# A change to a kernel

A Trainium2 kernel in Tile for eight cores. Each change is traced through the code before it is run; then its result is given, and at the end why.

## The inputs

From the reference program:

~~~python
kernel_name = 'mk_decoder_preln_d1_seqx_r8_2ab441'
~~~

The reference program's inputs, by name, type and shape, before any split over the cores:

~~~text
x: bfloat16 [4, 256, 128]
ctx_1024: bfloat16 [4, 256, 128]
L0_attn_W_qkv: bfloat16 [3072, 128]
L0_attn_b_qkv: bfloat16 [3072]
L0_attn_W_o: bfloat16 [128, 1024]
L0_attn_b_o: bfloat16 [128]
L0_xattn_Wq: bfloat16 [128, 128]
L0_xattn_bq: bfloat16 [128]
L0_xattn_Wk: bfloat16 [128, 128]
L0_xattn_bk: bfloat16 [128]
L0_xattn_Wv: bfloat16 [128, 128]
L0_xattn_bv: bfloat16 [128]
L0_xattn_Wo: bfloat16 [128, 128]
L0_xattn_bo: bfloat16 [128]
L0_ffn_Wr: bfloat16 [128, 8]
L0_ffn_br: bfloat16 [8]
L0_ffn_W1: bfloat16 [8, 128, 512]
L0_ffn_b1: bfloat16 [8, 512]
L0_ffn_W2: bfloat16 [8, 512, 128]
L0_ffn_b2: bfloat16 [8, 128]
~~~

## The kernel

This version passes the check below.

~~~python
import concourse.tile as tile, concourse.bass as bass
from concourse import mybir
from concourse.replica_groups import get_cc_xor_peer_info
BF = mybir.dt.bfloat16
F32 = mybir.dt.float32
A = mybir.ActivationFunctionType
AX = mybir.AxisListType
ALU = mybir.AluOpType
EPS_RMS = 1.1920929e-07
EPS_LN = 1e-05
ET = mybir.EngineType
I32 = mybir.dt.int32
DEN_LO, DEN_HI = 1.0e-18, 1.0e18
def input_shard_spec():
    return {
        "x": (("core_a", "core_b"), None, None),
        "ctx_1024": (("core_a", "core_b"), None, None),
        "L0_attn_W_qkv": ("hbm", None),
        "L0_attn_b_qkv": ("hbm",),
        "L0_attn_W_o": (None, "hbm"),
    }
def kernel(tc, ins, outs):
    nc = tc.nc
    out = outs[0]
    G = [list(range(8))]
    PE, DVE, ACT, POOL, SP = nc.tensor, nc.vector, nc.scalar, nc.gpsimd, nc.sync
    with tc.sbuf_pool(name="sb", bufs=1) as sb, tc.psum_pool(name="pp", bufs=7) as pp, tc.psum_pool(name="pw", bufs=1) as pw, \
            tc.manual_schedule(engines={ET.PE, ET.DVE, ET.Activation, ET.Pool, ET.SP}):
        def S(name, shape, dt=BF):
            return sb.tile(shape, dt, name=name)
        def bank():
            return pp.tile([128, 512], F32, name="bank")
        def bankb():
            return pp.tile([128, 1024], BF, name="bankb", tag="bank")
        def row(ap):
            return ap.rearrange("(o n) -> o n", o=1)
        def col(ap):
            return ap.rearrange("(p o) -> p o", o=1)
        def perm(w):
            return w.rearrange("p (j q d) -> p q j d", j=4, q=4)
        def permd(w):
            return w.rearrange("p (q j d) -> p q j d", j=4, q=4)
        xt = S("xt", [128, 2, 128])
        wqkv = [S(f"wqkv{i}", [128, 2, 3, 128]) for i in range(2)]
        bq4 = S("bq4", [128, 128, 3])
        ctx = S("ctx", [128, 2, 128])
        wo = S("wo", [128, 4, 128])
        xw = {n: S("x" + n, [128, 128]) for n in ("Wk", "Wv", "Wq", "Wo")}
        xbc = {"bv": S("xbv", [128, 1]), "bq": S("xbq", [1, 128]), "bk": S("xbk", [1, 128])}
        brow = S("brow", [128, 2, 128])
        oneb = S("oneb", [128, 256])
        xbo = S("xbo", [1, 128])
        xo = S("xo", [128, 128])
        bo = S("bo", [128, 128])
        wr = S("wr", [128, 8])
        br = S("br", [128, 8])
        b1c = S("b1c", [128, 128])
        b2 = S("b2", [128, 128])
        wn = S("wn", [128, 8], F32)
        wnb = S("wnb", [128, 128])
        w1 = S("w1", [128, 8, 512])
        w2 = S("w2", [128, 8, 4, 128])
        zb = S("zb", [128, 512])
        DVE.memset(zb[:], 0.0)
        POOL.memset(bq4[:], 0.0)
        POOL.memset(b2[:], 0.0)
        POOL.memset(br[:], 0.0)
        SP.dma_start(out=xt[:], in_=ins["x"][0].rearrange("(b p) d -> p b d", p=128))
        for i in range(2):
            SP.dma_start(out=wqkv[i][:], in_=ins["L0_attn_W_qkv"].rearrange("(i g p c) d -> i p g c d", i=2, p=128, c=3)[i])
        ACT.dma_start(out=bq4[0:4], in_=ins["L0_attn_b_qkv"].rearrange("(g p c) -> g p c", p=128, c=3))
        ACT.preload_act_table_set("natural_log_exp_and_others")
        ACT.dma_start(out=xbc["bk"][:], in_=row(ins["L0_xattn_bk"]))
        SP.dma_start(out=ctx[:], in_=ins["ctx_1024"][0].rearrange("(b p) d -> p b d", p=128))
        SP.dma_start(out=xw["Wk"][:], in_=ins["L0_xattn_Wk"][:, :])
        SP.dma_start(out=wo[:], in_=ins["L0_attn_W_o"].rearrange("o (g p) -> o g p", p=128))
        SP.dma_start(out=xw["Wv"][:], in_=ins["L0_xattn_Wv"][:, :])
        SP.dma_start(out=b1c[:, 0:32].rearrange("p (e c) -> p e c", c=4), in_=ins["L0_ffn_b1"].rearrange("e (p c) -> p e c", c=4))
        pid = SP.partition_id()
        SP.dma_start(out=xo[:], in_=ins["x"][0].rearrange("(p t) d -> p t d", t=2)[:, bass.ds(pid % 2, 1), :].rearrange("p t d -> p (t d)"))
        SP.dma_start(out=bo[:], in_=ins["L0_attn_b_o"][:].partition_broadcast(128))
        SP.dma_start(out=xw["Wq"][:], in_=ins["L0_xattn_Wq"][:, :])
        SP.dma_start(out=xbc["bq"][:], in_=row(ins["L0_xattn_bq"]))
        SP.dma_start(out=xbc["bv"][:], in_=col(ins["L0_xattn_bv"]))
        SP.dma_start(out=xbo[:], in_=row(ins["L0_xattn_bo"]))
        SP.dma_start(out=xw["Wo"][:], in_=ins["L0_xattn_Wo"][:, :])
        SP.dma_start(out=b2[0:8], in_=ins["L0_ffn_b2"][:, :])
        SP.dma_start(out=wr[:], in_=ins["L0_ffn_Wr"][:, :])
        SP.dma_start(out=br[0:1], in_=row(ins["L0_ffn_br"]))
        scratch = pw.tile([128, 512], F32, name="scratch")
        def warm(n, cols=512):
            for _ in range(n):
                PE.matmul(scratch[:, 0:cols], lhsT=zb[:, 0:128], rhs=zb[:, 0:cols], start=True, stop=True)
        mk0 = S("mk0", [128, 2, 256])
        DVE.memset(mk0[:], 0.0)
        epsr = S("epsr", [128, 2], F32)
        POOL.memset(epsr[:, 0:1], EPS_RMS * EPS_LN)
        POOL.memset(epsr[:, 1:2], EPS_LN)
        idf = S("idf", [128, 128], F32)
        POOL.memset(idf[:], 0.0)
        POOL.affine_select(out=idf[:], in_=idf[:], compare_op=ALU.not_equal, fill=1.0, base=0, pattern=[[-1, 128]], channel_multiplier=1)
        idb = S("idb", [128, 128])
        POOL.affine_select(out=mk0[:, :, 0:128], in_=mk0[:, :, 0:128], compare_op=ALU.is_ge, fill=-1.0e30, base=0, pattern=[[0, 2], [1, 128]], channel_multiplier=-1)
        onec = S("onec", [128, 1], F32)
        DVE.memset(onec[:], 1.0)
        ones = S("ones", [1, 128])
        DVE.memset(ones[:], 1.0)
        onesf = S("onesf", [1, 128], F32)
        DVE.memset(onesf[:], 1.0)
        Vp = S("Vp", [128, 2, 4, 160])
        onep = S("onep", [128, 160])
        DVE.memset(onep[:], 0.0)
        DVE.memset(onep[:].rearrange("p (j w) -> p j w", w=40)[:, :, 0:8], 1.0)
        DVE.tensor_copy(idb[:], idf[:])
        pidv = DVE.partition_id()
        POOL.memset(b1c[:, 32:128], 0.0)
        POOL.memset(Vp[:], 0.0)
        POOL.memset(wnb[:], 0.0)
        allr = S("allr", [1, 1], F32)
        POOL.memset(allr[:], 128.0 * 128)
        hm = S("hm", [128, 16], F32)
        POOL.memset(hm[:], 1.0)
        POOL.affine_select(out=hm[:], in_=hm[:], compare_op=ALU.is_ge, fill=0.0, base=0, pattern=[[-8, 16]], channel_multiplier=1)
        POOL.affine_select(out=hm[:], in_=hm[:], compare_op=ALU.is_ge, fill=0.0, base=7, pattern=[[8, 16]], channel_multiplier=-1)
        hm4 = S("hm4", [128, 4], F32)
        Wkp = S("Wkp", [128, 128])
        Wqp = S("Wqp", [128, 128], F32)
        cen = S("cen", [128, 128], F32)
        Wqc = S("Wqc", [128, 128], F32)
        xb = S("xb", [128, 128], F32)
        def check_rows(d, name):
            n = d.shape[-1]
            c1 = S(name + "c", [128, n], F32)
            c2 = S(name + "d", [128, n], F32)
            cnt = S(name + "n", [128, 1], F32)
            DVE.tensor_scalar(c1[:], d, DEN_LO, None, op0=ALU.is_ge)
            DVE.scalar_tensor_tensor(c2[:], d, DEN_HI, c1[:], op0=ALU.is_le, op1=ALU.mult, accum_out=cnt[:])
            return cnt
        def outside(d, name):
            n = d.shape[-1]
            c1 = S(name + "c", [128, n], F32)
            c2 = S(name + "d", [128, n], F32)
            POOL.tensor_scalar(c1[:], d, DEN_LO, DEN_HI, op0=ALU.max, op1=ALU.min)
            POOL.tensor_tensor(c2[:], c1[:], d, op=ALU.subtract)
            return c2
        def check_sum(cnt, p=None):
            p = p or bank()
            PE.matmul(p[:, 0:1], lhsT=cnt[:].to_broadcast([128, 128]), rhs=onec[:], start=True, stop=True)
            return p
        def check_flag(p, n, name):
            fl = S(name, [1, 1], I32)
            DVE.tensor_scalar(fl[:], p[0:1, 0:1], 128.0 * n - 0.5, None, op0=ALU.is_lt)
            return fl
        def count_flag(p, n, name):
            fl = S(name, [1, 1], I32)
            ACT.activation(fl[:], p[0:1, 0:1], A.Relu, bias=allr[:], scale=-1.0)
            return fl
        def load_flag(fl):
            return nc.values_load(fl[0:1, 0:1], engines=(ET.Activation, ET.PE, ET.DVE), min_val=0, max_val=128 * 128,
                                  skip_runtime_bounds_check_because="the flag is the result of a comparison")
        def rstd(mv, name, rms):
            r = S(name, list(mv.shape[:-1]) + [1], F32)
            ACT.activation(r[:], mv[..., 1:2], A.Ln, bias=epsr[:, 0:1] if rms else epsr[:, 1:2], scale=(1.0 + EPS_RMS) if rms else 1.0)
            ACT.activation(r[:], r[:], A.Exp, scale=-0.5)
            return r
        warm(2)
        st = S("st", [128, 2, 6], F32)
        mv = S("mv", [128, 2, 2], F32)
        for b in range(2):
            DVE.bn_stats(st[:, b, :], xt[:, b, :])
        for b in range(2):
            DVE.bn_aggr(mv[:, b, :], st[:, b, :])
        xm = S("xm", [128, 2, 128], F32)
        DVE.tensor_tensor(xm[:], xt[:], mv[:, :, 0:1].to_broadcast([128, 2, 128]), op=ALU.subtract)
        rs = rstd(mv, "rs", True)
        DVE.reduce_sum(hm4[:], hm[:].rearrange("p (a j) -> p j a", j=4), axis=AX.X)
        nt = S("nt", [128, 2, 128])
        DVE.tensor_tensor(nt[:], xm[:], rs[:].to_broadcast([128, 2, 128]), op=ALU.mult)
        POOL.memset(brow[:], 0.0)
        POOL.memset(oneb[:], 1.0)
        POOL.tensor_scalar(cen[:], idf[:], -1.0 / 128, None, op0=ALU.add)
        POOL.tensor_copy(permd(brow[0:1, 1]), perm(xbc["bk"][:]))
        POOL.tensor_copy(permd(Wkp[:]), perm(xw["Wk"][:]))
        POOL.dma_start(out=w1[:], in_=ins["L0_ffn_W1"].rearrange("e d h -> d e h"))
        POOL.tensor_add(xb[:], xo[:], bo[:])
        UH = [(0, 2), (1, 3), (4, 6), (5, 7), (0, 2, 4, 6), (1, 3, 5, 7)]
        UN = [256, 256, 256, 256, 128, 128]
        St = [None] * 6
        def smask(u):
            St[u] = bank()
            if u in (2, 3):
                PE.matmul(St[u][:].rearrange("p (a b) -> p a b", a=2)[:, :, 0:128], lhsT=idb[:], rhs=mk0[:, :, 0:128], start=True, stop=False)
                return
            rhs = mk0[:].rearrange("p a b -> p (a b)") if u < 4 else mk0[:, 0:1, 0:128].to_broadcast([128, 4, 128])
            PE.matmul(St[u][:], lhsT=idb[:], rhs=rhs, start=True, stop=False)
        WT = [S(f"WT{c}", [128, 4, 128]) for c in range(3)]
        def wtrans(c, gs=range(4), p=None, at=0):
            p = p or bankb()
            for i, g in enumerate(gs):
                PE.transpose(p[:, at + i * 128 : at + (i + 1) * 128], wqkv[g // 2][:, g % 2, c, :], idb[:])
            return p
        def flat(t):
            return t[:].rearrange("p a b -> p (a b)")
        qkp = {}
        qkT = {(c, i): S(f"qkT{c}{i}", [128, 2, 256]) for c in range(2) for i in range(2)}
        bcol = S("bcol", [128, 2, 4], F32)
        def proj(c, i):
            qkp[c, i] = bank()
            for a in range(2):
                PE.matmul(qkp[c, i][:, a * 256 : (a + 1) * 256], lhsT=WT[c][:, 2 * i + a, :], rhs=nT[:], start=True, stop=True)
        def qkevac(eng, c, i, sl=slice(0, 256)):
            src = qkp[c, i][:].rearrange("p (a b) -> p a b", a=2)[:, :, sl]
            dst = qkT[c, i][:, :, sl]
            if eng is ACT:
                for a in range(2):
                    ACT.activation(dst[:, a], src[:, a], A.Identity, bias=bcol[:, c, 2 * i + a : 2 * i + a + 1])
            else:
                DVE.tensor_tensor(dst, src, bcol[:, c, 2 * i : 2 * i + 2].unsqueeze(2).to_broadcast(list(dst.shape)), op=ALU.add)
        def smm(*us):
            for i in range(len(UH[us[0]])):
                for u in us:
                    h, n = UH[u][i], UN[u]
                    g, r = h // 2, slice(64 * (h % 2), 64 * (h % 2) + 64)
                    kb = 0 if u < 4 else 1
                    lhsT = qkT[1, g // 2][r, g % 2, kb * 128 : (kb + 1) * 128]
                    for a, b in ((0, 128), (128, 256)) if u in (2, 3) else ((0, n),):
                        PE.matmul(St[u][:, i * n + a : i * n + b], lhsT=lhsT, rhs=qkT[0, g // 2][r, g % 2, kb * 128 + a : kb * 128 + b],
                                  start=False, stop=(b == n and i == len(UH[u]) - 1))
        Eu = [S(f"E{u}", [128, len(UH[u]), UN[u]]) for u in range(6)]
        dens = S("dens", [128, 16], F32)
        UO = [0, 2, 4, 6, 8, 12]
        den = [dens[:, UO[u] : UO[u] + len(UH[u])] for u in range(6)]
        vs = [S(f"vs{u}", [128, len(UH[u]), 64]) for u in range(6)]
        def sexp(u, acc):
            n = UN[u]
            if acc:
                for i in range(len(UH[u])):
                    ACT.activation(Eu[u][:, i, :], St[u][:, i * n : (i + 1) * n], A.Exp, accum_out=dens[:, UO[u] + i : UO[u] + i + 1])
            else:
                ACT.activation(flat(Eu[u]), St[u][:], A.Exp)
        pv = [None, None]
        rec = S("rec", [128, 16], F32)
        def vrec(a, b):
            DVE.reciprocal(rec[:, a:b], dens[:, a:b])
        def vscale(u):
            n = len(UH[u])
            h0 = UH[u][0]
            src = pv[0 if u < 4 else 1][:].rearrange("p (h d) -> p h d", d=64)[:, h0 : h0 + 2 * n - 1 : 2, :]
            DVE.tensor_tensor(vs[u][:], src, rec[:, UO[u] : UO[u] + n].unsqueeze(2).to_broadcast([128, n, 64]), op=ALU.mult)
        smask(0)
        smask(1)
        warm(2)
        pwa = wtrans(0, (0, 1))
        wtrans(1, (0, 1), pwa, 256)
        for c in range(2):
            PE.matmul(scratch[:, 4 * c : 4 * c + 4], lhsT=bq4[:, :, c], rhs=idb[:, 0:4], start=True, stop=True)
        ACT.copy(flat(WT[0])[:, 0:256], pwa[:, 0:256])
        ACT.copy(flat(WT[1])[:, 0:256], pwa[:, 256:512])
        ACT.copy(bcol[:].rearrange("p a b -> p (a b)"), scratch[:, 0:8])
        pwb = wtrans(0, (2, 3))
        wtrans(1, (2, 3), pwb, 256)
        pT = bankb()
        for b in range(2):
            PE.transpose(pT[:, b * 128 : (b + 1) * 128], nt[:, b, :], idb[:])
        nT = S("nT", [128, 256])
        DVE.tensor_copy(nT[:], pT[:, 0:256])
        ACT.copy(flat(WT[0])[:, 256:512], pwb[:, 0:256])
        ACT.copy(flat(WT[1])[:, 256:512], pwb[:, 256:512])
        K0, K1 = slice(0, 128), slice(128, 256)
        proj(0, 0)
        proj(1, 0)
        qkevac(ACT, 0, 0)
        qkevac(DVE, 1, 0, K0)
        proj(0, 1)
        proj(1, 1)
        pw2 = wtrans(2)
        smm(0, 1)
        sexp(0, True)
        sexp(1, False)
        qkevac(DVE, 0, 1)
        qkevac(DVE, 1, 1, K0)
        smask(2)
        smask(3)
        DVE.tensor_copy(flat(WT[2]), pw2[:, 0:512])
        def pvmm(kb):
            pv[kb] = bank()
            for g in range(4):
                PE.matmul(pv[kb][:, g * 128 : (g + 1) * 128], lhsT=idb[:, g : g + 1].to_broadcast([128, 128]), rhs=bq4[:, :, 2], start=(g == 0), stop=False)
            PE.matmul(pv[kb][:], lhsT=nT[:, kb * 128 : (kb + 1) * 128], rhs=flat(WT[2]), start=False, stop=True)
        smm(2, 3)
        sexp(2, True)
        sexp(3, True)
        pc = bankb()
        for b in range(2):
            PE.transpose(pc[:, b * 128 : (b + 1) * 128], ctx[:, b, :], idb[:])
        qkevac(DVE, 1, 0, K1)
        qkevac(DVE, 1, 1, K1)
        cT = S("cT", [128, 256])
        DVE.tensor_copy(cT[:], pc[:, 0:256])
        pvmm(0)
        smask(4)
        smask(5)
        smm(4, 5)
        sexp(4, False)
        sexp(5, True)
        pk = scratch
        PE.matmul(pk[:, 0:256], lhsT=brow[:, 1], rhs=oneb[:], start=True, stop=False)
        PE.matmul(pk[:, 0:256], lhsT=Wkp[:], rhs=cT[:], start=False, stop=True)
        kc = S("kc", [128, 256])
        KX = S("KX", [128, 4, 256])
        ACT.copy(kc[:], pk[:, 0:256])
        DVE.reduce_sum(dens[:, 2:4], Eu[1][:], axis=AX.X)
        vrec(0, 4)
        vscale(0)
        vscale(1)
        vrec(4, 8)
        vscale(2)
        Wof = S("Wof", [128, 128], F32)
        b1f = S("b1f", [128, 32], F32)
        pvmm(1)
        pwo = bankb()
        for g in range(4):
            PE.transpose(pwo[:, g * 128 : (g + 1) * 128], wo[:, g, :], idb[:])
        WoT = S("WoT", [128, 4, 128])
        ACT.copy(flat(WoT), pwo[:, 0:512])
        DVE.reduce_sum(dens[:, 8:12], Eu[4][:], axis=AX.X)
        cnt1 = outside(dens[:], "k1")
        POOL.tensor_copy(permd(Wqp[:]), perm(xw["Wq"][:]))
        POOL.tensor_copy(permd(brow[0:1, 0]), perm(xbc["bq"][:]))
        vscale(3)
        vrec(8, 12)
        vrec(12, 16)
        vscale(4)
        pz = [None] * 4
        def zfill(g):
            pz[g] = bank()
            PE.matmul(pz[g][:, 0:256], lhsT=zb[:, 0:128], rhs=zb[:, 0:256], start=True, stop=False)
        def zmm(h, kb):
            g = h // 2
            u = [i for i in range(6) if h in UH[i] and (i < 4) == (kb == 0)][0]
            i = UH[u].index(h)
            o = pz[g][64 * (h % 2) : 64 * (h % 2) + 64, 0:256]
            if kb == 0:
                PE.matmul(o, lhsT=vs[u][:, i, :], rhs=Eu[u][:, i, :], start=False, stop=False)
            else:
                PE.matmul(o[:, 128:256], lhsT=vs[u][:, i, :], rhs=Eu[u][:, i, :], start=False, stop=True)
        for g in range(3):
            zfill(g)
        for h in (0, 1, 2, 3, 4):
            zmm(h, 0)
        zfill(3)
        for h in (6, 5, 7):
            zmm(h, 0)
        PE.matmul(scratch[:, 0:16], lhsT=onec[:].to_broadcast([128, 128]), rhs=cnt1[:], start=True, stop=True)
        for h in (0, 2, 4, 6):
            zmm(h, 1)
        vscale(5)
        fl1 = S("fl1", [1, 1], I32)
        k1f = S("k1f", [1, 16], F32)
        DVE.scalar_tensor_tensor(k1f[:], scratch[0:1, 0:16], 0.0, onesf[:, 0:16], op0=ALU.not_equal, op1=ALU.mult, accum_out=fl1[:])
        for h in (1, 3, 5, 7):
            zmm(h, 1)
        zT = [S(f"zT{g}", [128, 256]) for g in range(4)]
        part = S("part", [128, 2, 128], F32)
        def zevac():
            for g in range(4):
                (DVE.tensor_copy if g % 2 == 0 else ACT.copy)(zT[g][:], pz[g][:, 0:256])
        po = [None, None]
        def oproj(*gs):
            for qb in range(2):
                if po[qb] is None:
                    po[qb] = bank()
            for g in gs:
                for qb in range(2):
                    PE.matmul(po[qb][:, 0:128], lhsT=zT[g][:, qb::2], rhs=WoT[:, g, :], start=(g == 0), stop=(g == 2))
        zevac()
        rv1 = load_flag(fl1)
        warm(1, 256)
        oproj(0, 1, 3, 2)
        with tc.If(rv1 > 0):
            nm1 = S("nm1", [128, 16], F32)
            for kb in range(2):
                pvmm(kb)
                for u in range(4) if kb == 0 else (4, 5):
                    n, k = UN[u], len(UH[u])
                    smask(u)
                    smm(u)
                    DVE.tensor_reduce(nm1[:, UO[u] : UO[u] + k], St[u][:].rearrange("p (h q) -> p h q", q=n), axis=AX.X, op=ALU.max, negate=True)
                    for i in range(k):
                        ACT.activation(Eu[u][:, i, :], St[u][:, i * n : (i + 1) * n], A.Exp, bias=nm1[:, UO[u] + i : UO[u] + i + 1], accum_out=dens[:, UO[u] + i : UO[u] + i + 1])
                    vrec(UO[u], UO[u] + k)
                    vscale(u)
            for g in range(4):
                zfill(g)
            for kb in range(2):
                for h in range(8):
                    zmm(h, kb)
            zevac()
            oproj(0, 1, 3, 2)
        DVE.tensor_copy(part[:, 0, :], po[0][:, 0:128])
        ACT.copy(part[:, 1, :], po[1][:, 0:128])
        recv = S("recv", [128, 128], F32)
        with tc.collective(replica_groups=G, shared_outs=[recv[:]], sems=1, stream="pair") as cc:
            (sem,) = cc.sems
            for arm in tc.SwitchCoreId([ET.Pool], n=128):
                pi = get_cc_xor_peer_info(arm.logical, 1, node_id_4=arm.node_id_4)
                cc.remote_dma(recv[:], part[:, 1 - arm.logical % 2, :], remote_sem=sem, pid=pi.peer_pid, routing_id=pi.peer_routing_id, dma_engine_mask=pi.peer_dma_mask)
                cnt = bin(pi.peer_dma_mask).count("1")
            cc.wait_inc(sem, cnt, acquire=[recv[:]])
        for j in range(2):
            POOL.tensor_scalar(KX[:, j, :], kc[:], hm4[:, j : j + 1], None, op0=ALU.mult)
        POOL.dma_start(out=w2[:], in_=ins["L0_ffn_W2"].rearrange("e (p c) d -> p e c d", c=4))
        pwc = bank()
        PE.matmul(pwc[:, 0:128], lhsT=cen[:], rhs=Wqp[:], start=True, stop=True)
        ACT.copy(Wqc[:], pwc[:, 0:128])
        x2a = S("x2a", [128, 128], F32)
        DVE.tensor_add(x2a[:], part[:, bass.ds(pidv % 2, 1), :].rearrange("p a b -> p (a b)"), xb[:])
        px2 = bank()
        PE.matmul(px2[:, 0:128], lhsT=x2a[:], rhs=idf[:], start=True, stop=False)
        for j in range(2, 4):
            DVE.tensor_scalar(KX[:, j, :], kc[:], hm4[:, j : j + 1], None, op0=ALU.mult)
        x2 = S("x2", [128, 128], F32)
        DVE.tensor_add(x2[:], x2a[:], recv[:])
        def layernorm(xin, name, dt, fill=None, y=None):
            s6 = S(name + "s", [128, 6], F32)
            DVE.bn_stats(s6[:], xin[:])
            m2 = S(name + "m", [128, 2], F32)
            DVE.bn_aggr(m2[:], s6[:])
            xm = S(name + "x", [128, 128], F32)
            DVE.tensor_tensor(xm[:], xin[:], m2[:, 0:1].to_broadcast([128, 128]), op=ALU.subtract)
            r = rstd(m2, name + "r", False)
            if fill:
                fill()
            y = y or S(name, [128, 128], dt)
            DVE.tensor_tensor(y[:], xm[:], r[:].to_broadcast([128, 128]), op=ALU.mult)
            return y
        x2c = S("x2c", [128, 128], F32)
        PE.matmul(px2[:, 0:128], lhsT=recv[:], rhs=idf[:], start=False, stop=True)
        pvv = bank()
        for b in range(2):
            PE.matmul(pvv[:, b * 128 : (b + 1) * 128], lhsT=cT[:, b * 128 : (b + 1) * 128], rhs=xw["Wv"][:], start=True, stop=True)
        pb1 = bankb()
        PE.transpose(pb1[:, 0:128], b1c[:], idb[:])
        s2s = S("s2s", [128, 6], F32)
        DVE.bn_stats(s2s[:], x2[:])
        x2T = S("x2T", [128, 128], F32)
        ACT.copy(x2T[:], px2[:, 0:128])
        m2s = S("m2s", [128, 2], F32)
        DVE.bn_aggr(m2s[:], s2s[:])
        r2 = rstd(m2s, "r2", False)
        pq2, py = bank(), bank()
        PE.matmul(pq2[:, 0:128], lhsT=brow[:, 0], rhs=oneb[:, 0:128], start=True, stop=False)
        PE.matmul(py[:, 0:128], lhsT=x2T[:], rhs=Wqc[:], start=True, stop=True)
        pcv = bank()
        PE.matmul(pcv[:, 0:128], lhsT=xbc["bv"][:].to_broadcast([128, 128]), rhs=xw["Wo"][:], start=True, stop=False)
        PE.matmul(pcv[:, 0:128], lhsT=ones[:], rhs=xbo[:], start=False, stop=True)
        Yr = S("Yr", [128, 128])
        DVE.tensor_tensor(Yr[:], py[:, 0:128], r2[:].to_broadcast([128, 128]), op=ALU.mult)
        for d, t in ((Wof, xw["Wo"][:]), (b1f, b1c[:, 0:32])):
            ACT.copy(d[:], t)
        PE.matmul(pq2[:, 0:128], lhsT=Yr[:], rhs=idb[:], start=False, stop=True)
        QT = S("QT", [128, 128])
        for hf in range(2):
            DVE.tensor_copy(QT[:, 64 * hf : 64 * hf + 64], pq2[:, 64 * hf : 64 * hf + 64])
        DVE.tensor_add(x2c[:], pcv[:, 0:128], x2[:])
        b1T = S("b1T", [128, 128])
        DVE.tensor_copy(b1T[:], pb1[:, 0:128])
        for b in range(2):
            DVE.tensor_copy(Vp[:, b].rearrange("p q (j w) -> p q j w", w=40)[:, :, :, 0:8], pvv[:, b * 128 : (b + 1) * 128].rearrange("p (j q d) -> p j q d", j=4, d=8))
        warm(1)
        E2 = [S(f"E2_{q}", [128, 2, 2, 4, 64]) for q in range(4)]
        pc3 = bank()
        px, pt3 = pc3[:, 256:384], pc3[:, 384:512]
        pOD = [pc3[:, 0:128], scratch[:, 0:128]]
        rd = S("rd", [128, 2, 64], F32)
        OT = S("OT", [128, 128], F32)
        def s2(hf, *qs):
            ps = {q: bank() for q in qs}
            for kb in range(2):
                for j in range(4):
                    for q in qs:
                        r = slice(32 * q, 32 * q + 32)
                        PE.matmul(ps[q][:, kb * 256 + j * 64 : kb * 256 + (j + 1) * 64], lhsT=KX[r, j, kb * 128 : (kb + 1) * 128], rhs=QT[r, 64 * hf : 64 * hf + 64],
                                  start=True, stop=True, tile_position=(32 * q, 0))
            for q in qs:
                ACT.activation(E2[q][:, hf].rearrange("p a b c -> p (a b c)"), ps[q][:], A.Exp, scale=float(8.0**-0.5))
        def pvfill(hf):
            PE.matmul(pOD[hf], lhsT=zb[:, 0:128], rhs=zb[:, 0:128], start=True, stop=False)
        def pv2(hf, q):
            for o in (0, 64):
                for kb in range(2):
                    for j in range(4):
                        lhsT = Vp[:, kb, j, 32 * q : 32 * q + 32] if o == 0 else onep[:, 32 * q : 32 * q + 32]
                        PE.matmul(pOD[hf][32 * j : 32 * j + 32, o : o + 64], lhsT=lhsT, rhs=E2[q][:, hf, kb, j, :], start=False, stop=(q == 3 and o > 0 and kb == 1), tile_position=(0, 32 * j))
        def on2(hf):
            if hf == 0:
                DVE.reciprocal(rd[:, hf, :], pOD[hf][:, 64:128])
            else:
                ACT.activation(rd[:, hf, :], pOD[hf][:, 64:128], A.Ln)
                ACT.activation(rd[:, hf, :], rd[:, hf, :], A.Exp, scale=-1.0)
            DVE.tensor_tensor(OT[:, 64 * hf : 64 * hf + 64], pOD[hf][:, 0:64], rd[:, hf, :], op=ALU.mult)
        def wo2():
            PE.matmul(px, lhsT=OT[:], rhs=Wof[:], start=True, stop=True)
        ph = [None] * 8
        def b1fill(e, t=None):
            ph[e] = t or bank()
            PE.matmul(ph[e][:], lhsT=b1T[:], rhs=idb[:, 4 * e : 4 * e + 4].unsqueeze(2).to_broadcast([128, 4, 128]), start=True, stop=False)
        s2(0, 0)
        s2(0, 1, 2, 3)
        s2(1, 0, 1)
        warm(3)
        s2(1, 2, 3)
        warm(2)
        pvfill(0)
        pvfill(1)
        for q in range(4):
            pv2(0, q)
        on2(0)
        for q in range(4):
            pv2(1, q)
        on2(1)
        for e in range(3):
            b1fill(e)
        wo2()
        cnt2 = check_rows(rd[:].rearrange("p a b -> p (a b)"), "k2")
        pf2 = check_sum(cnt2, scratch)
        for e in range(3, 6):
            b1fill(e)
        x3 = S("x3", [128, 128], F32)
        n3 = S("n3", [128, 128], F32)
        def ln3(k, fill=None, mid=None):
            DVE.tensor_add(x3[:], px, x2c[:])
            if mid:
                mid()
            layernorm(x3, "n3" + k, F32, fill, n3)
        rv2 = []
        fl2 = []
        ln3("a", lambda: rv2.append(load_flag(fl2[0])), lambda: fl2.append(count_flag(pf2, 128, "fl2")))
        warm(3)
        with tc.If(rv2[0] > 0):
            scale = float(8.0**-0.5)
            nm2 = S("nm2", [128, 16], F32)
            dn2 = S("dn2", [128, 16], F32)
            Eq = S("Eq", [128, 256], F32)
            for h in range(16):
                j, q = h // 4, h % 4
                r = slice(32 * q, 32 * q + 32)
                PE.matmul(scratch[:, 0:256], lhsT=QT[r, :], rhs=KX[r, j, :], start=True, stop=True, tile_position=(32 * q, 0))
                DVE.tensor_reduce(nm2[:, h : h + 1], scratch[:, 0:256], axis=AX.X, op=ALU.max, negate=True)
                ACT.mul(nm2[:, h : h + 1], nm2[:, h : h + 1], scale)
                ACT.activation(Eq[:], scratch[:, 0:256], A.Exp, bias=nm2[:, h : h + 1], scale=scale, accum_out=dn2[:, h : h + 1])
                DVE.reciprocal(dn2[:, h : h + 1], dn2[:, h : h + 1])
                ACT.mul(Eq[:], Eq[:], dn2[:, h : h + 1])
                for kb in range(2):
                    PE.transpose(scratch[:, 256 + kb * 128 : 256 + (kb + 1) * 128], Eq[:, kb * 128 : (kb + 1) * 128], idf[:])
                for kb in range(2):
                    ACT.copy(E2[q][:, :, kb, j, :], scratch[:, 256 + kb * 128 : 256 + (kb + 1) * 128].rearrange("p (a b) -> p a b", a=2))
            pvfill(0)
            for kb in range(2):
                for q in range(4):
                    for j in range(4):
                        PE.matmul(pOD[0][32 * j : 32 * j + 32, :], lhsT=Vp[:, kb, j, 32 * q : 32 * q + 32], rhs=E2[q][:, :, kb, j, :], start=False, stop=(kb == 1 and q == 3), tile_position=(0, 32 * j))
            DVE.tensor_copy(OT[:], pOD[0])
            wo2()
            ln3("b")
        PE.transpose(pt3, n3[:], idf[:])
        psc, pwt, pb2 = pc3[:, 0:8], pc3[:, 128:256], pc3[:, 256:384]
        b1fill(6, scratch)
        n3T = S("n3T", [128, 128])
        ACT.copy(n3T[:], pt3)
        n3lo = S("n3lo", [128, 128])
        DVE.tensor_tensor(n3lo[:], pt3, n3T[:], op=ALU.subtract)
        H = [S(f"H{e}", [128, 512]) for e in range(8)]
        def up(e, cs=range(4)):
            fill = e < 7
            ph[e] = ph[e] or bank()
            for c in cs:
                PE.matmul(ph[e][:, c * 128 : (c + 1) * 128], lhsT=w1[:, e, c::4], rhs=n3T[:], start=not fill, stop=(not fill or c == 3))
        def relu_act(e):
            ACT.activation(H[e][:], ph[e][:], A.Relu)
        def relu_dve(e):
            DVE.tensor_scalar(H[e][:], ph[e][:], 0.0, None, op0=ALU.max)
        def relu_dve4(e):
            for c in range(4):
                DVE.tensor_scalar(H[e][:, c * 128 : (c + 1) * 128], ph[e][:, c * 128 : (c + 1) * 128], b1f[:, 4 * e + c : 4 * e + c + 1], 0.0, op0=ALU.add, op1=ALU.max)
        def relu_act4(e):
            for c in range(4):
                ACT.activation(H[e][:, c * 128 : (c + 1) * 128], ph[e][:, c * 128 : (c + 1) * 128], A.Relu, bias=b1f[:, 4 * e + c : 4 * e + c + 1])
        fin = S("fin", [128, 128])
        yo = {}
        def down(e):
            yo[e] = bank()
            for c in range(4):
                PE.matmul(yo[e][:, 0:128], lhsT=H[e][:, c * 128 : (c + 1) * 128], rhs=w2[:, e, c, :], start=(c == 0), stop=(c == 3))
        def acc(e, prev, name):
            o = S(name, [128, 128], F32)
            if prev is None:
                DVE.tensor_scalar(o[:], yo[e][:, 0:128], wn[:, e : e + 1], None, op0=ALU.mult)
            else:
                DVE.scalar_tensor_tensor(o[:], yo[e][:, 0:128], wn[:, e : e + 1], prev[:], op0=ALU.mult, op1=ALU.add)
            return o
        up(0)
        relu_act(0)
        up(1, range(2))
        PE.matmul(psc, lhsT=idb[:, 0:1].to_broadcast([128, 128]), rhs=br[:], start=True, stop=False)
        PE.matmul(psc, lhsT=n3T[:], rhs=wr[:], start=False, stop=False)
        PE.matmul(psc, lhsT=n3lo[:], rhs=wr[:], start=False, stop=True)
        top = S("top", [128, 8], F32)
        DVE.max(top[:], psc)
        ml = S("ml", [128, 1], F32)
        DVE.tensor_scalar(ml[:], top[:, 0:1], -1.0, None, op0=ALU.mult)
        ex = S("ex", [128, 8], F32)
        ACT.activation(ex[:], psc, A.Exp, bias=ml[:])
        up(1, range(2, 4))
        relu_dve(1)
        up(2)
        relu_act(2)
        up(3)
        relu_act(3)
        wgt = S("wgt", [128, 8], F32)
        ssm = S("ssm", [128, 1], F32)
        DVE.scalar_tensor_tensor(wgt[:], psc, top[:, 1:2], ex[:], op0=ALU.is_ge, op1=ALU.mult, accum_out=ssm[:])
        rsm = S("rsm", [128, 1], F32)
        DVE.reciprocal(rsm[:], ssm[:])
        DVE.tensor_scalar(wnb[:, 0:8], wgt[:], rsm[:], None, op0=ALU.mult)
        POOL.tensor_scalar(wn[:], wgt[:], rsm[:], None, op0=ALU.mult)
        up(4)
        relu_act(4)
        up(5)
        relu_dve(5)
        up(6)
        down(0)
        wnT = S("wnT", [128, 128])
        PE.matmul(pwt, lhsT=wnb[:], rhs=idb[:], start=True, stop=True)
        down(1)
        down(2)
        ACT.copy(wnT[:], pwt)
        up(7)
        relu_act(6)
        relu_act4(7)
        a = acc(0, x3, "a0")
        b = acc(1, None, "a1")
        a = acc(2, a, "a2")
        PE.matmul(pb2, lhsT=wnT[:], rhs=b2[:], start=True, stop=True)
        bb = S("ab", [128, 128], F32)
        DVE.tensor_add(bb[:], pb2, b[:])
        down(3)
        a = acc(3, a, "a3")
        down(4)
        b = acc(4, bb, "a4")
        down(5)
        a = acc(5, a, "a5")
        down(6)
        b = acc(6, b, "a6")
        down(7)
        a = acc(7, a, "a7")
        DVE.tensor_add(fin[:], a[:], b[:])
        every = S("every", [128, 8, 128])
        with tc.collective(replica_groups=G, shared_outs=[every[:]], sems=1) as cc:
            (sem,) = cc.sems
            inc = cc.remote_dma_broadcast_einops(every[:], fin[:], remote_sem=sem, repeat="R p f -> S p R f")
            cc.wait_inc(sem, inc, acquire=[every[:]])
        SP.dma_start(out=out.rearrange("a (p t) d -> p a (t d)", t=2), in_=every[:].rearrange("p (a t) d -> p a (t d)", t=2))
~~~

## The check

Each version is built for the chip and then run in the instruction-level simulator with its race detector on. The run must end, and the outputs must be finite and agree with the reference within bounds. A version can fail by a data race, a semaphore race, a deadlock, NaN or inf, wrong values, a read of memory that it has not written, or a refusal by the build. The simulator fills memory that was never written with NaN and refuses most reads of bytes that still belong to an earlier tile. Tile gives a tile its slot at its first write; tiles of one tag take their slots in the order in which the code first writes them, while other ready work may be reordered; a deadlock over slots is found when the kernel is built.

## Change 1, to the kernel above

~~~diff
--- before.py
+++ after.py
@@ -183,7 +183,7 @@
         POOL.tensor_copy(permd(Wkp[:]), perm(xw["Wk"][:]))
         POOL.dma_start(out=w1[:], in_=ins["L0_ffn_W1"].rearrange("e d h -> d e h"))
         POOL.tensor_add(xb[:], xo[:], bo[:])
-        UH = [(0, 2), (1, 3), (4, 6), (5, 7), (0, 2, 4, 6), (1, 3, 5, 7)]
+        UH = [(0, 1), (2, 3), (4, 6), (5, 7), (0, 2, 4, 6), (1, 3, 5, 7)]
         UN = [256, 256, 256, 256, 128, 128]
         St = [None] * 6
         def smask(u):
@@ -208,6 +208,14 @@
             qkp[c, i] = bank()
             for a in range(2):
                 PE.matmul(qkp[c, i][:, a * 256 : (a + 1) * 256], lhsT=WT[c][:, 2 * i + a, :], rhs=nT[:], start=True, stop=True)
+        def proj0(a):
+            qkp[a] = bank()
+            for c in range(2):
+                PE.matmul(qkp[a][:, c * 256 : (c + 1) * 256], lhsT=WT[c][:, a, :], rhs=nT[:], start=True, stop=True)
+        def qevac0(a):
+            ACT.activation(qkT[0, 0][:, a], qkp[a][:, 0:256], A.Identity, bias=bcol[:, 0, a : a + 1])
+        def kevac0(a, sl):
+            DVE.tensor_tensor(qkT[1, 0][:, a, sl], qkp[a][:, 256:512][:, sl], bcol[:, 1, a : a + 1].to_broadcast([128, 128]), op=ALU.add)
         def qkevac(eng, c, i, sl=slice(0, 256)):
             src = qkp[c, i][:].rearrange("p (a b) -> p a b", a=2)[:, :, sl]
             dst = qkT[c, i][:, :, sl]
@@ -245,7 +253,8 @@
         def vscale(u):
             n = len(UH[u])
             h0 = UH[u][0]
-            src = pv[0 if u < 4 else 1][:].rearrange("p (h d) -> p h d", d=64)[:, h0 : h0 + 2 * n - 1 : 2, :]
+            step = UH[u][1] - h0
+            src = pv[0 if u < 4 else 1][:].rearrange("p (h d) -> p h d", d=64)[:, h0 : h0 + step * (n - 1) + 1 : step, :]
             DVE.tensor_tensor(vs[u][:], src, rec[:, UO[u] : UO[u] + n].unsqueeze(2).to_broadcast([128, n, 64]), op=ALU.mult)
         smask(0)
         smask(1)
@@ -267,14 +276,15 @@
         ACT.copy(flat(WT[0])[:, 256:512], pwb[:, 0:256])
         ACT.copy(flat(WT[1])[:, 256:512], pwb[:, 256:512])
         K0, K1 = slice(0, 128), slice(128, 256)
-        proj(0, 0)
-        proj(1, 0)
-        qkevac(ACT, 0, 0)
-        qkevac(DVE, 1, 0, K0)
+        for a in range(2):
+            proj0(a)
+            qevac0(a)
+            kevac0(a, K0)
         proj(0, 1)
         proj(1, 1)
         pw2 = wtrans(2)
-        smm(0, 1)
+        smm(0)
+        smm(1)
         sexp(0, True)
         sexp(1, False)
         qkevac(DVE, 0, 1)
@@ -293,7 +303,8 @@
         pc = bankb()
         for b in range(2):
             PE.transpose(pc[:, b * 128 : (b + 1) * 128], ctx[:, b, :], idb[:])
-        qkevac(DVE, 1, 0, K1)
+        kevac0(0, K1)
+        kevac0(1, K1)
         qkevac(DVE, 1, 1, K1)
         cT = S("cT", [128, 256])
         DVE.tensor_copy(cT[:], pc[:, 0:256])
~~~

### Trace

1. The diff, hunk by hunk:
- `UH`: units 0 and 1 change from heads (0,2),(1,3) to (0,1),(2,3). This touches `smm`, `vs`, `Eu`, `vscale`, `zmm` and the `tc.If(rv1 > 0)` path.
- `proj0/qevac0/kevac0`: new `qkp[0]`, `qkp[1]` of tag `bank`, Q in columns 0:256 and K in 256:512. They replace `qkp[0,0]` and `qkp[1,0]`.
- `vscale`: the step comes from `UH[u][1] - h0`.
- Main sequence: `proj0(a); qevac0(a); kevac0(a, K0)` for a = 0, 1, and `smm(0); smm(1)` in place of `smm(0, 1)`.
- The K1 evacuation: `kevac0(0, K1)`, `kevac0(1, K1)`.

2. Indices in `vscale`. u=0: h0=0, step=1, n=2, slice 0:2:1, heads 0,1. u=1: 2:4:1, heads 2,3. u=2: 4, step 2, 4:7:2, heads 4,6. u=4: 0:7:2, heads 0,2,4,6. u=5: 1:8:2, heads 1,3,5,7. All match `UH`.
`zmm` looks up `UH[i]` and `.index(h)`: h=1 gives u=0, i=1; h=2 gives u=1, i=0. `vs[0]` and `vs[1]` are both scaled before the first `zmm`. `dens` columns 0..3 are still all filled, 0:2 by `accum_out` and 2:4 by `reduce_sum`. The mapping is right.

3. Data in `proj0`. a=0: c=0 writes `qkp[0][:, 0:256]` with `WT[0][:, 0, :]`, c=1 writes 256:512 with `WT[1][:, 0, :]`. Each has `start=True`. The second start clears the bank's written bits but not its data, and nothing accumulates on 0:256 afterwards, so Q survives. `WT[0]`/`WT[1]` blocks 0 and 1 come from the `pwa` copies. `qevac0(0)` adds `bcol[:, 0, 0:1]`, the same bias as the old a=0; `kevac0(0)` uses `bcol[:, 1, 0:1]`. The keys `qkp[0]` and `qkp[0, 1]` are distinct. Operand shapes in `kevac0` are all [128,128], and output goes to SBUF. Legal.

4. ACT reads `qkp[a][:, 0:256]` while DVE reads `qkp[a][:, 256:512]` of the same bank. Can these two meet? Disjoint columns would not save them on the chip. Tile, however, serializes any two engines on the same bank of one tensor, so the DVE read waits for the ACT read. Closed, at a cost in time only.

5. Slots, 7 in tag `bank`. Program order up to `pw2`: St0, St1, pwa, pwb, pT; the latter three have their last readers before `proj0(0)`. Then `qkp[0]`, `qkp[1]`, `qkp[0,1]`, `qkp[1,1]`, `pw2` with St0, St1: exactly 7 live. Both new tiles now live until K1.
At `smask(2)`, St0, St1 (exps) and `qkp[0,1]` (DVE evac) have been released by earlier lines; St2 and St3 fit, total 6. `pw2` is released by the `WT[2]` copy, St2 and St3 by their exps, and `pc` brings the count to 4. `pvmm(0)` follows the K1 evacuations. Each allocation finds its releasing readers earlier in program order, and those do not depend on later PE work. No cycle.

6. K halves. `smm(0)` and `smm(1)` use kb=0, columns 0:128 of K, and the full 256 of Q. `kevac0(a, K0)` fills those for a = 0, 1, and `qevac0` fills all 256 of Q. Units 4 and 5 use kb=1, filled by `kevac0(0, K1)`, `kevac0(1, K1)` and `qkevac(DVE, 1, 1, K1)` before `smm(4, 5)`. Nothing unwritten is read.

7. Now the PE rows in `smm(0)`, run by hand, with `r = slice(64 * (h % 2), ...)`.
- i=0: h=0, g=0, rows 0:64. `lhsT = qkT[1,0][0:64, 0, 0:128]`, rhs `qkT[0,0][0:64, 0, 0:256]`, output `St[0][:, 0:256]`.
- i=1: h=1, g=0, rows 64:128. Output `St[0][:, 256:512]`.
Both contract over K=64, so the first occupies row groups 0–1 of the array and the second row groups 2–3. Both write 128 partitions of the same 2 KiB bank, all four quadrants. `smm(1)` does the same: h=2 rows 0:64, h=3 rows 64:128, both to `St[1]`.

8. Does something order these two? Same queue, consecutive. The second one's operands, `qkT[1,0][64:128, 0]` and `qkT[0,0][64:128, 0]`, come from the same `kevac0(0)`/`qevac0(0)` instructions as the first's, so no new wait separates them. Matmuls start and finish in program order, but the Trainium skill's tensor-engine page says matmuls on differing row groups overlap in the array, starting about 4 ns apart. Its PSUM page says two TensorE writes from different row tiles of one tiling mode into one bank × quadrant raise the collision error (at 4 or more columns each; here 256), and software must keep them apart. Tile gives two TensorE instructions queue order only, which does not cover row tiles. Not closed.

9. Was this present before? Old unit 0, heads (0,2): both rows 0:64 into `St[0]`. Old unit 1, heads (1,3): both rows 64:128 into `St[1]`. `smm(0, 1)` alternated rows low/high, and each change of row tile also changed bank. Units (4,6),(5,7),(0,2,4,6),(1,3,5,7) keep this property. In `s2`, each q has its own bank `ps[q]`. `pv2` and `zmm` vary column tiles only, on disjoint partitions. So the new pairing is the one place in the main path where row tiles share a bank.

10. The preceding `smask(0)` matmul contracts 128 rows and needs the whole array, so it does not overlap either score matmul by row group. It puts nothing between h=0 and h=1. At the boundary from `smm(0)` to `smm(1)`, h=1 (high rows, St0) is followed by h=2 (low rows, St1): different banks, harmless.

11. The `tc.If` path calls `smm(u)` for u=0 and 1 with the same pairing and has the same fault, but the ordinary run meets it earlier.

12. Weighing: numeric mapping, bank lifetimes and the ACT/DVE reads hold. The remaining fault is the first pair in `smm(0)`: two concurrent row-tile writes into bank `St[0]`, on every schedule because they are adjacent and share their producers. The forecast is a PSUM bank conflict, reported as a data race; the residual doubt is whether the detector models PE row tiles.

Verdict before the run: it fails with a data race (chance of passing: 17 in 100).

### Result

The version failed with a data race.

~~~text
concourse.bass_interp.WorkerRaceCondition: Worker process crashed during simulation: 1 (exit code 1), 2 (exit code 1), 3 (exit code 1), 4 (exit code 1), 5 (exit code 1), 6 (exit code 1), 7 (exit code 1), 8 (exit code 1)
Worker 1 raised bass_rust.PsumBankConflict: PSUM bank conflict (core 0): PE WRITE(bank_247) and the earlier PE WRITE(bank_247) both use PSUM bank 0, partitions 0-31, and nothing orders them: the earlier instruction is PE instruction #62 and engine PE is only synchronized with PE instructions through #40. PSUM collision: two Tensor Engine matmuls from different row tiles (stationary operands at SBUF partitions 0 and 64, tiling mode 64x128) write the same PSUM bank quadrant (partitions 0-127 and 0-127) without ordering. The PE array runs different row tiles of one tiling mode concurrently; on tr [cut]
Prior Instruction I-296 :  PE Matmult out=[dt.float32@bank_247_set:[[512, 128], [1, 256]]] in=[dt.bfloat16@qkT00_228_set:[[512, 64], [1, 256]], dt.bfloat16@qkT10_230_set:[[512, 64], [1, 128]]] start_tensor_calc=False stop_tensor_calc=False tile_size=(64, 128) tile_position=(0, 0) ldweights=False  layer=timed_kernel
Current Instruction I-297 :  PE Matmult out=[dt.float32@bank_247_set+256:[[512, 128], [1, 256]]] in=[dt.bfloat16@qkT00_228_set+32768:[[512, 64], [1, 256]], dt.bfloat16@qkT10_230_set+32768:[[512, 64], [1, 128]]] start_tensor_calc=False stop_tensor_calc=True tile_size=(64, 128) tile_position=(64, 0) ldweights=False  update:S[PE_88]+=2 layer=timed_kernel
Prior Instruction Traceback:
File "kernel.py", line 286, in kernel
smm(0)
File "kernel.py", line 235, in smm
PE.matmul(St[u][:, i * n + a : i * n + b], lhsT=lhsT, rhs=qkT[0, g // 2][r, g % 2, kb * 128 + a : kb * 128 + b],
~~~

## Why change 1 failed

Another version passed the same check. Against the failing version (the hunks that bear on the fault; 3 others are left out):

~~~diff
--- before.py
+++ after.py
@@ -183,7 +183,7 @@
         POOL.tensor_copy(permd(Wkp[:]), perm(xw["Wk"][:]))
         POOL.dma_start(out=w1[:], in_=ins["L0_ffn_W1"].rearrange("e d h -> d e h"))
         POOL.tensor_add(xb[:], xo[:], bo[:])
-        UH = [(0, 1), (2, 3), (4, 6), (5, 7), (0, 2, 4, 6), (1, 3, 5, 7)]
+        UH = [(0, 2), (1, 3), (4, 6), (5, 7), (0, 2, 4, 6), (1, 3, 5, 7)]
         UN = [256, 256, 256, 256, 128, 128]
         St = [None] * 6
         def smask(u):
@@ -276,15 +267,18 @@
         ACT.copy(flat(WT[0])[:, 256:512], pwb[:, 0:256])
         ACT.copy(flat(WT[1])[:, 256:512], pwb[:, 256:512])
         K0, K1 = slice(0, 128), slice(128, 256)
+        pq = [bank(), None]
+        PE.matmul(pq[0][:, 0:256], lhsT=WT[0][:, 0, :], rhs=nT[:], start=True, stop=True)
+        proj(1, 0)
+        pq[1] = bank()
+        PE.matmul(pq[1][:, 0:256], lhsT=WT[0][:, 1, :], rhs=nT[:], start=True, stop=True)
+        qkevac(DVE, 1, 0, K0)
         for a in range(2):
-            proj0(a)
-            qevac0(a)
-            kevac0(a, K0)
+            ACT.activation(qkT[0, 0][:, a], pq[a][:, 0:256], A.Identity, bias=bcol[:, 0, a : a + 1])
         proj(0, 1)
         proj(1, 1)
         pw2 = wtrans(2)
-        smm(0)
-        smm(1)
+        smm(0, 1)
         sexp(0, True)
         sexp(1, False)
         qkevac(DVE, 0, 1)
~~~

The real fault is a collision of two row tiles in one PSUM bank. `UH = [(0, 1), (2, 3), ...` puts heads 0 and 1 into unit 0. With `r = slice(64 * (h % 2), 64 * (h % 2) + 64)`, `smm(0)` contracts head 0 over partitions 0 to 63 and head 1 over 64 to 127. Both outputs lie in `St[0]`, at columns 0:256 and 256:512 of one 2 KiB bank, over 128 partitions. The message names that pair: I-296 at tile_position (0, 0) and I-297 at (64, 0), both on `bank_247`, with PE synchronized only through #40.

The deciding rule comes from the message and the skill's PSUM page. Different row tiles of one tiling mode run concurrently and may not write one bank × quadrant unordered, and software must prevent it. Queue order does not suffice, nor do disjoint columns.

The cure is the line `UH = [(0, 2), (1, 3), ...`. Unit 0 then uses only low rows and unit 1 only high rows, each in its own bank. `smm(0, 1)` alternates row tiles across two banks, which keeps different tiles adjacent without sharing a bank. Restoring that call alone would leave heads 0 and 1 in `St[0]`. This cures the fault rather than silencing the check.

A chip would be harmed: the page reports error 1004 for such writes at 4 or more fp32 columns, and these have 256. This kernel itself was not run on one.

The trace in hindsight. The forecast was right. Steps 7 and 8 decided it: rows 0:64 and 64:128, both into `St[0]`, with queue order only. Step 9 correctly found what had protected the passing kernel, heads of equal parity in each score bank. The recount of step 5 holds: St0, St1, four projection banks and `pw2` make 7. The result settles step 12's doubt whether the detector models row tiles. The same pairing in the `tc.If` path of step 11 was not reached, so it remains not run.

To carry over. When heads or units are regrouped so that one PSUM bank collects several matmuls, compute each operand's start partition: adjacent matmuls with K below 128 from different row tiles of one tiling mode must not write the same bank and quadrant on queue order alone.
